# A change to a kernel

A Trainium2 kernel in Tile for eight cores. Each change is traced through the code before it is run; then its result is given, and at the end why.

## The inputs

From the reference program:

~~~python
kernel_name = 'mk_xattn_ffn_d1_seqx_r8_7d4d0a'
~~~

The reference program's inputs, by name, type and shape, before any split over the cores:

~~~text
x: bfloat16 [32, 128, 128]
ctx_1024: bfloat16 [32, 128, 128]
L0_xattn_W_qkv: bfloat16 [128, 3072]
L0_xattn_W_out: bfloat16 [1024, 128]
L0_xattn_b_out: bfloat16 [128]
L0_ffn_Wg: bfloat16 [16, 128]
L0_ffn_bg: bfloat16 [16]
L0_ffn_Wgu: bfloat16 [16, 128, 256]
L0_ffn_bgu: bfloat16 [16, 256]
L0_ffn_Wd: bfloat16 [16, 128, 128]
L0_ffn_bd: bfloat16 [16, 128]
~~~

## The kernel

This version passes the check below.

~~~python
import concourse.bass as bass
from concourse import mybir
from concourse.libnrt import CoreAddress, get_dma_mask_from_physical, logical_to_physical_core_id
F32 = mybir.dt.float32
BF = mybir.dt.bfloat16
FH = mybir.dt.float16
ACT = mybir.ActivationFunctionType
ALU = mybir.AluOpType
AX = mybir.AxisListType
ENG = mybir.EngineType
B8 = ("core_a", "core_b", "hbm")
NB, NH, NE, T = 4, 16, 16, 512
NSEL = 4
CLIP_V = (0, 6, 11)
TORD = (0, 1)
PAIRS = (4, 7, 9, 12)
DVE_H = (8, 10, 13, 15)
SAFE_LO, SAFE_HI = 1e-16, 1e16
GMAX = 11.914 / (1.0 + 2.718281828459045 ** -11.914)
def input_shard_spec():
    return {"x": (B8, None, None), "ctx_1024": (B8, None, None)}
def kernel(tc, ins, outs):
    nc = tc.nc
    x, ctx = ins["x"], ins["ctx_1024"]
    out = outs[0]
    V, S, P, G = nc.vector, nc.scalar, nc.tensor, nc.gpsimd
    with tc.sbuf_pool(name="const", bufs=1) as cp, tc.sbuf_pool(name="work", bufs=3) as wp, \
            tc.sbuf_pool(name="slow", bufs=1) as fp, \
            tc.tile_pool(name="ps", bufs=1, space=bass.MemoryType.PSUM) as pp, \
            tc.manual_schedule(engines={ENG.PE, ENG.Activation, ENG.DVE, ENG.Pool}):
        def bank(dt=F32):
            return pp.tile([128, 512 if dt == F32 else 1024], dt, tag="bk", name="bk", bufs=6)
        def half():
            return bank(FH)
        x2t = [pp.tile([128, 4, 128], F32, name=f"x2t{k}") for k in range(2)]
        x2p = [x2t[b % 2][:, b // 2] for b in range(NB)]
        xt = cp.tile([128, NB, 128], BF, name="xt")
        ct = cp.tile([128, NB, 128], BF, name="ct")
        xc = cp.tile([128, NB, 128], BF, name="xc")
        wqkv = cp.tile([128, 3072], BF, name="wqkv")
        wout = cp.tile([128, 8, 128], BF, name="wout")
        wgu = cp.tile([128, NE, 256], BF, name="wgu")
        wd = cp.tile([128, NE, 128], BF, name="wd")
        sm = cp.tile([16, 128 + 256], BF, name="sm")
        bd = cp.tile([128, 128], BF, name="bd")
        brow = cp.tile([128, 128 + 16], BF, name="brow")
        wb = fp.tile([128, 6144], BF, tag="wqf", name="wb")[:, 0:4096].rearrange("p (e f) -> p e f", e=NE)
        wgu2 = cp.tile([128, NE, 256], FH, name="wgu2")
        bgs = cp.tile([16, 256], FH, name="bgs")
        bgc = cp.tile([16, 1], BF, name="bgc")
        wg0 = cp.tile([16, 1], F32, name="wg0")
        wgd = cp.tile([16, 128], F32, name="wgd")
        whl = cp.tile([16, 2, 128], FH, name="whl")
        xn2 = cp.tile([128, NB, 128], FH, name="xn2")
        W = ins["L0_xattn_W_qkv"]
        S.preload_act_table_set("natural_log_exp_and_others")
        idh = cp.tile([128, 128], FH, name="idh")
        idb = cp.tile([128, 128], BF, name="idb")
        one0 = cp.tile([128, 128], BF, name="one0")
        epsr = cp.tile([128, 1], F32, name="epsr")
        v = cp.tile([128, NB, NH, 65], FH, name="v")
        sel = cp.tile([128, NSEL, 128], FH, name="sel")
        cwT = cp.tile([128, T], FH, name="cwT")
        wz = cp.tile([128, T], BF, name="wz")
        V.memset(wz[:], 0.0)
        V.memset(idh[:], 0.0)
        V.memset(epsr[:], 1e-5)
        V.memset(brow[:], 0.0)
        V.memset(bd[:], 0.0)
        V.memset(one0[:], 0.0)
        V.memset(one0[0:1], 1.0)
        onec = cp.tile([128, 1], BF, name="onec")
        nc.sync.dma_start(out=xc[:], in_=x[:, :, :].rearrange("b p d -> (b p) d").rearrange("(p j) d -> p j d", j=NB))
        S.dma_start(out=ct[:], in_=ctx[:, :, :].rearrange("b p d -> (b p) d").rearrange("(p j) d -> p j d", j=NB))
        nc.sync.dma_start(out=wqkv[:, 1024:2048], in_=W[:, 1024:2048])
        S.dma_start(out=wqkv[:, 2048:3072], in_=W[:, 2048:3072])
        nc.sync.dma_start(out=wqkv[:, 0:1024], in_=W[:, 0:1024])
        nc.sync.dma_start(out=xt[:], in_=x[:, :, :].rearrange("b p d -> p b d"))
        nc.sync.dma_start(out=wout[:], in_=ins["L0_xattn_W_out"][:, :].rearrange("(c p) d -> p c d", p=128))
        nc.sync.dma_start(out=sm[:, 0:128], in_=ins["L0_ffn_Wg"][:, :])
        nc.sync.dma_start(out=sm[:, 128:384], in_=ins["L0_ffn_bgu"][:, :])
        nc.sync.dma_start(out=brow[0:1, 0:128], in_=ins["L0_xattn_b_out"][:].unsqueeze(0))
        nc.sync.dma_start(out=brow[0:1, 128:144], in_=ins["L0_ffn_bg"][:].unsqueeze(0))
        nc.sync.dma_start(out=bd[0:16], in_=ins["L0_ffn_bd"][:, :])
        nc.sync.dma_start(out=bgc[:], in_=ins["L0_ffn_bg"][:].unsqueeze(1))
        nc.sync.dma_start(out=wgu[:], in_=ins["L0_ffn_Wgu"][:, :, :].rearrange("e h f -> h e f"))
        nc.sync.dma_start(out=wb, in_=ins["L0_ffn_Wgu"][:, 0, :].unsqueeze(0).to_broadcast([128, NE, 256]))
        nc.sync.dma_start(out=wd[:], in_=ins["L0_ffn_Wd"][:, :, :].rearrange("e f h -> f e h"))
        G.affine_select(out=idh[:], in_=idh[:], pattern=[[-1, 128]], compare_op=ALU.not_equal,
                        fill=1.0, base=0, channel_multiplier=1)
        V.tensor_copy(idb[:], idh[:])
        G.memset(onec[:], 1.0)
        G.memset(v[:, :, :, 64:65], 1.0)
        pw = bank()
        for i in range(5):
            P.matmul(pw[:], wz[:, 0:128], wz[:], start=True, stop=True)
        xl = [xc[:, b] for b in range(NB)]
        xl2 = x2p
        rsall = cp.tile([128, 2, NB], F32, name="rsall")
        mvall = cp.tile([128, 2, NB, 2], F32, name="mvall")
        def ln_stats(src, bs, k):
            st = wp.tile([128, NB, 6], F32, name="st")
            for b in bs:
                V.bn_stats(out=st[:, b], in_=src[b])
            for b in bs:
                V.bn_aggr(out=mvall[:, k, b], in_=st[:, b])
        def ln_rstd(bs, k):
            s = slice(bs[0], bs[-1] + 1)
            lv = wp.tile([128, NB], F32, name="lv")
            S.activation(lv[:, s], mvall[:, k, s, 1], ACT.Ln, bias=epsr[:])
            S.activation(rsall[:, k, s], lv[:, s], ACT.Exp, scale=-0.5)
        def ln_apply(dst, src, b, k, eng):
            eng.tensor_scalar(out=dst[:, b, k:128], in0=src[b][:, k:128], scalar1=mvall[:, k, b, 0:1], scalar2=rsall[:, k, b:b + 1],
                              op0=ALU.subtract, op1=ALU.mult)
        xn = cp.tile([128, NB, 128], FH, name="xn")
        cT = cp.tile([128, T], BF, name="cT")
        xnT = cp.tile([128, T], FH, name="xnT")
        kT = cp.tile([128, 8, T], FH, name="kT")
        qT = cp.tile([128, 8, T], FH, name="qT")
        def cp_to(eng, o, i):
            if eng == "A":
                S.copy(o, i)
            else:
                V.tensor_copy(o, i)
        def proj(kind, j, eng):
            for i in range(len(eng)):
                p = bank()
                if kind == "v":
                    P.matmul(p[:], cT[:, j * 128:(j + 1) * 128], wqkv[:, 2048 + i * 512:2048 + (i + 1) * 512], start=True, stop=True)
                    cp_to(eng[i], v[:, j, i * 8:i * 8 + 8, 0:64], p[:].rearrange("p (h d) -> p h d", d=64))
                    continue
                dst, base, rhs = (kT, 1024, cT) if kind == "k" else (qT, 0, xnT)
                P.matmul(p[:], wqkv[:, base + (j + i) * 128:base + (j + i + 1) * 128], rhs[:], start=True, stop=True)
                cp_to(eng[i], dst[:, j + i], p[:])
        ln_stats(xl, [0, 1], 0)
        ln_rstd([0, 1], 0)
        p = bank(BF)
        for b in range(NB):
            P.transpose(p[:, b * 128:(b + 1) * 128], ct[:, b], idb[:])
        S.copy(cT[:].rearrange("d (p j) -> d p j", j=NB), p[:, 0:T].rearrange("d (j p) -> d p j", j=NB))
        ln_stats(xl, [2, 3], 0)
        ln_rstd([2, 3], 0)
        for w in (512, 128, 128):
            P.matmul(pw[:, 0:w], wz[:, 0:128], wz[:, 0:w], start=True, stop=True)
        ln_apply(xn, xl, 0, 0, V)
        ln_apply(xn, xl, 1, 0, V)
        ln_apply(xn, xl, 2, 0, V)
        ln_apply(xn, xl, 3, 0, V)
        px = [bank(FH), bank(FH)]
        xv = xnT[:].rearrange("d (p j) -> d p j", j=NB)
        proj("k", 0, "A")
        for b in range(2):
            P.transpose(px[0][:, b * 128:(b + 1) * 128], xn[:, b], idh[:])
        V.tensor_copy(xv[:, :, 0:2], px[0][:, 0:256].rearrange("d (j p) -> d p j", j=2))
        proj("k", 1, "A")
        for b in range(2, 4):
            P.transpose(px[1][:, (b - 2) * 128:(b - 1) * 128], xn[:, b], idh[:])
        V.tensor_copy(xv[:, :, 2:4], px[1][:, 0:256].rearrange("d (j p) -> d p j", j=2))
        proj("k", 2, "AV")
        proj("q", 0, "VA")
        proj("v", 0, "AV")
        proj("q", 2, "VA")
        proj("k", 4, "AV")
        proj("q", 4, "VA")
        G.memset(cwT[:], 0.0)
        G.memset(sel[:], 0.0)
        G.affine_select(out=sel[:], in_=sel[:], pattern=[[-1, NSEL], [0, 128]], compare_op=ALU.not_equal,
                        fill=1.0, base=0, channel_multiplier=1)
        bdh = cp.tile([128, 128], FH, name="bdh")
        G.memset(xn2[:, :, 0:1], 1.0)
        G.tensor_copy(wg0[:], sm[:, 0:1])
        G.tensor_scalar(out=wgd[:], in0=sm[:, 0:128], scalar1=wg0[:], scalar2=None, op0=ALU.subtract)
        G.tensor_copy(wgd[:, 0:1], bgc[:])
        G.tensor_copy(whl[:, 0], wgd[:])
        G.tensor_tensor(out=whl[:, 1], in0=wgd[:], in1=whl[:, 0], op=ALU.subtract)
        G.tensor_copy(bgs[:, 0:256:2], sm[:, 128:384:2])
        G.tensor_scalar(out=bgs[:, 1:256:2], in0=sm[:, 129:384:2], scalar1=1.0, scalar2=None, op0=ALU.add)
        for e in range(0, NE, 2):
            G.tensor_tensor(out=wgu2[:, e:e + 2], in0=wgu[:, e:e + 2], in1=wb[:, e:e + 2], op=ALU.subtract)
        nc.sync.dma_start(out=wgu2[0:1], in_=bgs[:])
        rcall = cp.tile([128, NB, NH], F32, name="rcall")
        pd, et, ot, oTt, pot, ptt, pl = {}, {}, {}, {}, {}, {}, {}
        def hb(n):
            return n % 2, n // 2
        def rcv(n, a):
            hf, b = hb(n)
            return rcall[:, b, hf * 8 + a * 4:hf * 8 + a * 4 + 4]
        def dots(n):
            hf, b = hb(n)
            bs = slice(b * 128, (b + 1) * 128)
            pd[n] = [bank(), bank()]
            for i in range(8):
                r = slice((i % 2) * 64, (i % 2) * 64 + 64)
                j = hf * 4 + i // 2
                P.matmul(pd[n][i % 2][:, (i // 2) * 128:(i // 2 + 1) * 128], kT[r, j, bs], qT[r, j, bs], start=True, stop=True)
        def expo(n):
            et[n] = [wp.tile([128, 4, 128], BF, name=f"e{a}") for a in range(2)]
            for a in range(2):
                S.activation(et[n][a][:].rearrange("p h q -> p (h q)"), pd[n][a][:], ACT.Exp, scale=0.125)
        def av(n, a):
            hf, b = hb(n)
            pot[n, a] = bank()
            for i in range(4):
                P.matmul(pot[n, a][:, i * 65:i * 65 + 65], et[n][a][:, i], v[:, b, hf * 8 + 2 * i + a], start=True, stop=True)
        def pov(n, a):
            return pot[n, a][:, 0:260].rearrange("p (h d) -> p h d", d=65)
        def rec(n, a):
            V.reciprocal(rcv(n, a), pov(n, a)[:, :, 64])
        def norm(n, a):
            if a == 0:
                ot[n] = wp.tile([128, 4, 2, 64], FH, name="o")
            V.tensor_tensor(out=ot[n][:, :, a], in0=pov(n, a)[:, :, 0:64], in1=rcv(n, a).unsqueeze(2).to_broadcast([128, 4, 64]), op=ALU.mult)
        def tr(n):
            of = ot[n][:].rearrange("p h a d -> p (h a d)")
            ptt[n] = half()
            for j in range(4):
                P.transpose(ptt[n][:, j * 128:(j + 1) * 128], of[:, j * 128:(j + 1) * 128], idh[:])
        def oev(n, eng):
            oTt[n] = wp.tile([128, 4, 128], FH, name="oT")
            cp_to(eng, oTt[n][:].rearrange("p j q -> p (j q)"), ptt[n][:, 0:512])
        def outp(n):
            hf, b = hb(n)
            for j in range(4):
                P.matmul(x2p[b], oTt[n][:, j], wout[:, hf * 4 + j], start=False, stop=False, skip_group_check=True)
        xn2T = cp.tile([128, T], FH, name="xn2T")
        wgh = cp.tile([128, 2, 16], FH, name="wgh")
        m8 = cp.tile([128, NB, 8], F32, name="m8")
        mid = cp.tile([128, NB], F32, name="mid")
        lg = cp.tile([128, NB, 16], F32, name="lg")
        mk = cp.tile([128, NB, 16], F32, name="mk")
        cw = cp.tile([128, NB, 16], FH, name="cw")
        def prep():
            pb = bank(FH)
            for k in range(2):
                P.transpose(pb[:, k * 16:k * 16 + 16], whl[:, k], idh[0:16, 0:16])
            V.tensor_copy(wgh[:].rearrange("p k e -> p (k e)"), pb[:, 0:32])
        def x2init():
            G.tensor_scalar(out=bdh[:], in0=bd[:], scalar1=1.702, scalar2=None, op0=ALU.mult)
            for b in range(NB):
                P.matmul(x2p[b], idb[:], xt[:, b], start=(b < 2), stop=False, skip_group_check=True)
                P.matmul(x2p[b], one0[:], brow[:, 0:128], start=False, stop=False, skip_group_check=True)
            P.matmul(x2t[0][:, 2], wz[:, 0:128], wz[:, 0:128], start=False, stop=False, skip_group_check=True)
        def warm(k):
            for i in range(k):
                P.matmul(x2t[0][:, 2], wz[:, 0:128], wz[:, 0:128], start=False, stop=False, skip_group_check=True)
        def warmb(k):
            w = bank()
            for i in range(k):
                P.matmul(w[:, 0:128], wz[:, 0:128], wz[:, 0:128], start=True, stop=True)
        def xn2tr(b):
            ptt["x", b] = half()
            P.transpose(ptt["x", b][:, 0:128], xn2[:, b], idh[:])
        def xn2ev(b, eng="V"):
            cp_to(eng, xn2T[:, b * 128:(b + 1) * 128], ptt["x", b][:, 0:128])
        def logits(b):
            pl[b] = bank()
            P.matmul(pl[b][:, 0:16], xn2T[:, b * 128:(b + 1) * 128], wgh[:, 0], start=True, stop=False)
            P.matmul(pl[b][:, 0:16], xn2T[:, b * 128:(b + 1) * 128], wgh[:, 1], start=False, stop=True)
        ls = cp.tile([128, NB, 16], F32, name="ls")
        def top2(b, copy=True):
            V.max(out=m8[:, b], in_=pl[b][:, 0:16])
            if copy:
                V.tensor_copy(ls[:, b], pl[b][:, 0:16])
        def route(b):
            m = [m8[:, b, k:k + 1].to_broadcast([128, 16]) for k in range(2)]
            G.tensor_tensor(out=lg[:, b], in0=ls[:, b], in1=m[0], op=ALU.subtract)
            G.tensor_tensor(out=ls[:, b], in0=ls[:, b], in1=m[1], op=ALU.subtract)
            G.tensor_scalar(out=mk[:, b], in0=ls[:, b], scalar1=0.0, scalar2=None, op0=ALU.is_ge)
            G.tensor_tensor(out=lg[:, b], in0=lg[:, b], in1=ls[:, b], op=ALU.add)
        def route_v(b):
            L = pl[b][:, 0:16]
            V.tensor_tensor(out=mid[:, b:b + 1], in0=m8[:, b, 0:1], in1=m8[:, b, 1:2], op=ALU.add)
            V.tensor_scalar(out=mk[:, b], in0=L, scalar1=m8[:, b, 1:2], scalar2=None, op0=ALU.is_ge)
            V.tensor_scalar(out=lg[:, b], in0=L, scalar1=2.0, scalar2=mid[:, b:b + 1], op0=ALU.mult, op1=ALU.subtract)
        good = cp.tile([128, 68], BF, name="good")
        chk = cp.tile([128, 68], BF, name="chk")
        flg = cp.tile([1, 1], mybir.dt.int32, name="flg")
        def goodness(o, w, src):
            G.tensor_scalar(out=good[:, o:o + w], in0=src, scalar1=SAFE_LO, scalar2=None, op0=ALU.is_ge)
            G.tensor_scalar(out=chk[:, o:o + w], in0=src, scalar1=SAFE_HI, scalar2=None, op0=ALU.is_le)
        extra = {-2: [("k", 6, "AV"), ("q", 6, "VA"), ("v", 1, "AV")], -1: [("v", 2, "AV"), ("v", 3, "VA")]}
        for n in range(-2, 6):
            if n + 2 < 8:
                dots(n + 2)
                expo(n + 2)
            if n in (3, 5):
                ln_rstd([(n - 3) // 2], 1)
            for kind, j, eng in extra.get(n, []):
                proj(kind, j, eng)
            if n == -1:
                x2init()
            if 0 <= n + 1 < 8:
                for a in range(2):
                    av(n + 1, a)
                rec(n + 1, 0)
                rec(n + 1, 1)
            if 0 <= n:
                tr(n)
                oev(n, "V" if n in (3, 5) else "A")
            if 0 <= n + 1 < 8:
                norm(n + 1, 0)
                norm(n + 1, 1)
            if 0 <= n - 1:
                outp(n - 1)
            if n == 0:
                prep()
            if n == 4:
                xn2tr(0)
                xn2ev(0)
            if n == 5:
                logits(0)
            if n == 3:
                ln_apply(xn2, xl2, 0, 1, V)
            if n in (2, 4):
                ln_stats(xl2, [(n - 2) // 2], 1)
        av(7, 0)
        av(7, 1)
        outp(5)
        warmb(4)
        tr(6)
        oev(6, "A")
        rec(7, 0)
        rec(7, 1)
        norm(7, 0)
        norm(7, 1)
        tr(7)
        st = wp.tile([128, NB, 6], F32, name="st")
        V.bn_stats(out=st[:, 2], in_=x2p[2])
        outp(6)
        V.bn_aggr(out=mvall[:, 1, 2], in_=st[:, 2])
        ln_rstd([2], 1)
        oev(7, "V")
        goodness(0, 64, rcall[:].rearrange("p b h -> p (b h)"))
        warmb(4)
        outp(7)
        top2(0)
        ln_apply(xn2, xl2, 2, 1, V)
        route(0)
        V.bn_stats(out=st[:, 3], in_=x2p[3])
        xn2tr(2)
        xn2ev(2, "A")
        warmb(5)
        V.bn_aggr(out=mvall[:, 1, 3], in_=st[:, 3])
        ln_rstd([3], 1)
        ln_apply(xn2, xl2, 1, 1, V)
        logits(2)
        top2(2)
        xn2tr(1)
        warmb(4)
        xn2ev(1, "A")
        S.preload_act_table_set("silu_and_others")
        ln_apply(xn2, xl2, 3, 1, V)
        xn2tr(3)
        route(2)
        logits(1)
        warmb(4)
        xn2ev(3)
        top2(1, False)
        route_v(1)
        goodness(64, 4, rsall[:, 1])
        G.tensor_tensor(out=good[:], in0=chk[:], in1=good[:], op=ALU.mult)
        logits(3)
        pgs, ss, us, ht, pcs, scs, rs = {}, {}, {}, {}, {}, {}, {}
        def paired(i):
            return i in PAIRS or i - 1 in PAIRS
        def slot(d, i, dt, name, bufs):
            if i in d:
                return d[i]
            if not paired(i):
                d[i] = wp.tile([128, T], dt, name=name, bufs=bufs)[:]
            else:
                k = i if i in PAIRS else i - 1
                t = wp.tile([128, 2, T], dt, name=name + "2", bufs=min(bufs, 4))
                d[k], d[k + 1], d["p", k] = t[:, 0], t[:, 1], t[:].rearrange("p k t -> p (k t)")
            return d[i]
        def gu(i, then=None):
            pgs[i] = [bank()]
            if then is not None:
                pcs[then] = bank()[:]
            pgs[i].append(bank())
            for k in range(2):
                P.matmul(pgs[i][k][:], wgu2[:, i, k:256:2], xn2T[:], start=True, stop=True)
        def silu(i):
            S.activation(slot(ss, i, BF, "s", 4), pgs[i][0][:], ACT.Silu, scale=1.702)
        def relu(i):
            if i not in CLIP_V:
                S.copy(slot(rs, i, FH, "r", 3), pgs[i][1][:])
        def up_clip(i):
            V.tensor_scalar(out=slot(us, i, BF, "u", 6), in0=pgs[i][1][:], scalar1=8.0, scalar2=-6.0, op0=ALU.min, op1=ALU.max)
        def selmm(i):
            if i < NSEL:
                if i not in pcs:
                    pcs[i] = bank()[:]
                P.matmul(pcs[i], sel[:, i], cwT[:], start=True, stop=True)
        def cwspread():
            for e in range(NSEL, NE):
                if paired(e):
                    if e in PAIRS:
                        pcb = cp.tile([128, 2, T], FH, name=f"pcb{e}")
                        pcs["p", e] = pcb[:].rearrange("p k t -> p (k t)")
                    pcs[e] = pcb[:, int(e not in PAIRS)]
                else:
                    pcs[e] = cp.tile([128, T], FH, name=f"pcb{e}")[:]
                nc.sync.dma_start(out=pcs[e], in_=cwT[e:e + 1].unsqueeze(1).to_broadcast([1, 128, T]))
        late = []
        def flush():
            while late:
                m = late.pop()
                V.tensor_tensor(out=ht[m][:], in0=scs[m], in1=us[m], op=ALU.mult)
        def pre(i):
            slot(scs, i, BF, "sc", 6)
            V.tensor_scalar(out=ss[i], in0=ss[i], scalar1=GMAX, scalar2=None, op0=ALU.min)
            if i not in CLIP_V:
                V.tensor_scalar(out=slot(us, i, BF, "u", 6), in0=rs[i], scalar1=8.0, scalar2=-6.0, op0=ALU.min, op1=ALU.max)
            G.tensor_tensor(out=scs[i], in0=ss[i], in1=us[i], op=ALU.mult)
        def dve(i):
            if i in PAIRS:
                return
            if i in TORD:
                ht[i] = wp.tile([128, T], BF, name="h", bufs=8)
                V.tensor_tensor(out=ht[i][:], in0=scs[i], in1=pcs[i], op=ALU.mult)
                return
            k = ("p", i - 1) if paired(i) else i
            slot(us, i, BF, "u", 6)
            slot(scs, i, BF, "sc", 6)
            for m in ((i - 1, i) if paired(i) else (i,)):
                ht[m] = wp.tile([128, T], BF, name="h", bufs=8)
            if i < NSEL:
                V.scalar_tensor_tensor(out=scs[k], in0=ss[k], scalar=GMAX, in1=pcs[k], op0=ALU.min, op1=ALU.mult)
            else:
                V.tensor_scalar(out=ss[k], in0=ss[k], scalar1=GMAX, scalar2=None, op0=ALU.min)
            flush()
            if i == NE - 1:
                V.tensor_tensor(out=scs[k], in0=ss[k], in1=pcs[k], op=ALU.mult)
            if i not in CLIP_V:
                V.tensor_scalar(out=us[k], in0=rs[k], scalar1=8.0, scalar2=-6.0, op0=ALU.min, op1=ALU.max)
            elif i:
                if i > 1:
                    up_clip(i)
            if NSEL <= i < NE - 1:
                V.tensor_tensor(out=scs[k], in0=ss[k], in1=pcs[k], op=ALU.mult)
            for m in ((i - 1, i) if paired(i) else (i,)):
                if m in DVE_H:
                    late.append(m)
                else:
                    G.tensor_tensor(out=ht[m][:], in0=scs[m], in1=us[m], op=ALU.mult)
        def down(i):
            for b in range(NB):
                P.matmul(x2p[b], ht[i][:, b * 128:(b + 1) * 128], wd[:, i], start=False, stop=(i == NE - 1),
                         skip_group_check=True)
        def check():
            nonlocal pf
            pf = bank()
            P.matmul(pf[0:1, 0:68], onec[:], good[:], start=True, stop=True)
        pf = None
        def fallback():
            def f32(name, shape, src, eng):
                t = fp.tile(shape, F32, name=name)
                eng.tensor_copy(t[:], src)
                return t
            def bk():
                return pp.tile([128, 512], F32, tag="bk", name="bk", bufs=6)
            idf = f32("idf", [128, 128], idh[:], V)
            wqf = fp.tile([128, 3072], F32, tag="wqf", name="wqf")
            V.tensor_copy(wqf[:], wqkv[:])
            wof = f32("wof", [128, 8, 128], wout[:], V)
            pb = pp.tile([128, 1024], BF, tag="bk", name="bk", bufs=6)
            P.transpose(pb[:, 0:16], sm[:, 0:128], idb[0:16, 0:16])
            P.transpose(pb[:, 16:32], sm[:, 128:384:2], idb[0:16, 0:16])
            P.transpose(pb[:, 32:48], sm[:, 129:384:2], idb[0:16, 0:16])
            wgf = f32("wgf", [128, 16], pb[:, 0:16], V)
            bs17 = fp.tile([128, 16], F32, name="bs17")
            bu1 = fp.tile([128, 16], F32, name="bu1")
            V.tensor_scalar(out=bs17[:], in0=pb[:, 16:32], scalar1=1.702, scalar2=None, op0=ALU.mult)
            V.tensor_scalar(out=bu1[:], in0=pb[:, 32:48], scalar1=1.0, scalar2=None, op0=ALU.add)
            x2f = fp.tile([128, NB, 128], F32, name="x2f")
            xfT = fp.tile([128, T], F32, name="xfT")
            cfT = fp.tile([128, T], F32, name="cfT")
            for j in range(NB):
                for dst in (xfT, cfT):
                    f = fp.tile([128, 128], F32, name="f", bufs=2)
                    if dst is xfT:
                        V.tensor_scalar(out=f[:], in0=xc[:, j], scalar1=mvall[:, 0, j, 0:1], scalar2=rsall[:, 0, j:j + 1],
                                        op0=ALU.subtract, op1=ALU.mult)
                    else:
                        V.tensor_copy(f[:], ct[:, j])
                    p = bk()
                    P.transpose(p[:, 0:128], f[:], idf[:])
                    V.tensor_copy(dst[:].rearrange("d (p j) -> d j p", j=NB)[:, j], p[:, 0:128])
            for b in range(NB):
                two = [xfT[:, b * 128:(b + 1) * 128], cfT[:, b * 128:(b + 1) * 128]]
                qk = fp.tile([128, 2, 8, 128], F32, name="qk")
                for w in range(2):
                    for j in range(8):
                        p = bk()
                        P.matmul(p[:, 0:128], wqf[:, w * 1024 + j * 128:w * 1024 + j * 128 + 128], two[w], start=True, stop=True)
                        V.tensor_copy(qk[:, w, j], p[:, 0:128])
                vf = fp.tile([128, 1024], F32, name="vf")
                for i in range(2):
                    p = bk()
                    P.matmul(p[:], two[1], wqf[:, 2048 + i * 512:2560 + i * 512], start=True, stop=True)
                    V.tensor_copy(vf[:, i * 512:(i + 1) * 512], p[:])
                of = fp.tile([128, 1024], F32, name="of")
                mx = fp.tile([128, NH], F32, name="mx")
                su = fp.tile([128, NH], F32, name="su")
                for h in range(NH):
                    r = slice((h % 2) * 64, (h % 2) * 64 + 64)
                    p = bk()
                    P.matmul(p[:, 0:128], qk[r, 0, h // 2], qk[r, 1, h // 2], start=True, stop=True)
                    V.tensor_reduce(out=mx[:, h:h + 1], in_=p[:, 0:128], axis=AX.X, op=ALU.max)
                    V.tensor_scalar(out=mx[:, h:h + 1], in0=mx[:, h:h + 1], scalar1=-0.125, scalar2=None, op0=ALU.mult)
                    ef = fp.tile([128, 128], F32, name="f", bufs=2)
                    S.activation(ef[:], p[:, 0:128], ACT.Exp, scale=0.125, bias=mx[:, h:h + 1])
                    V.tensor_reduce(out=su[:, h:h + 1], in_=ef[:], axis=AX.X, op=ALU.add)
                    V.reciprocal(su[:, h:h + 1], su[:, h:h + 1])
                    p = bk()
                    P.transpose(p[:, 0:128], ef[:], idf[:])
                    eT = fp.tile([128, 128], F32, name="eT", bufs=2)
                    V.tensor_copy(eT[:], p[:, 0:128])
                    p = bk()
                    P.matmul(p[:, 0:64], eT[:], vf[:, h * 64:h * 64 + 64], start=True, stop=True)
                    V.tensor_scalar(out=of[:, h * 64:h * 64 + 64], in0=p[:, 0:64], scalar1=su[:, h:h + 1], scalar2=None, op0=ALU.mult)
                oT = fp.tile([128, 8, 128], F32, name="oTf")
                for j in range(8):
                    p = bk()
                    P.transpose(p[:, 0:128], of[:, j * 128:(j + 1) * 128], idf[:])
                    V.tensor_copy(oT[:, j], p[:, 0:128])
                p = bk()
                for j in range(8):
                    P.matmul(p[:, 0:128], oT[:, j], wof[:, j], start=(j == 0), stop=(j == 7))
                V.tensor_tensor(out=x2f[:, b], in0=p[:, 0:128], in1=xt[:, b], op=ALU.add)
                p = bk()
                P.matmul(p[:, 0:128], one0[:], brow[:, 0:128], start=True, stop=True)
                V.tensor_tensor(out=x2f[:, b], in0=p[:, 0:128], in1=x2f[:, b], op=ALU.add)
                st = fp.tile([128, 6], F32, name="stf")
                mv = fp.tile([128, 2], F32, name="mvf")
                V.bn_stats(out=st[:], in_=x2f[:, b])
                V.bn_aggr(out=mv[:], in_=st[:])
                S.activation(mv[:, 1:2], mv[:, 1:2], ACT.Ln, bias=epsr[:])
                S.activation(mv[:, 1:2], mv[:, 1:2], ACT.Exp, scale=-0.5)
                f = fp.tile([128, 128], F32, name="f", bufs=2)
                V.tensor_scalar(out=f[:], in0=x2f[:, b], scalar1=mv[:, 0:1], scalar2=mv[:, 1:2], op0=ALU.subtract, op1=ALU.mult)
                p = bk()
                P.transpose(p[:, 0:128], f[:], idf[:])
                fT = fp.tile([128, 128], F32, name="fT", bufs=2)
                V.tensor_copy(fT[:], p[:, 0:128])
                V.tensor_copy(xn2T[:, b * 128:(b + 1) * 128], p[:, 0:128])
                p = bk()
                P.matmul(p[:, 0:16], fT[:], wgf[:], start=True, stop=True)
                V.tensor_copy(lg[:, b], p[:, 0:16])
                p = bk()
                P.matmul(p[:, 0:16], one0[:], brow[:, 128:144], start=True, stop=True)
                V.tensor_tensor(out=lg[:, b], in0=p[:, 0:16], in1=lg[:, b], op=ALU.add)
                V.max(out=m8[:, b], in_=lg[:, b])
                V.tensor_scalar(out=mk[:, b], in0=lg[:, b], scalar1=m8[:, b, 1:2], scalar2=None, op0=ALU.is_ge)
                V.tensor_scalar(out=lg[:, b], in0=lg[:, b], scalar1=m8[:, b, 0:1], scalar2=None, op0=ALU.subtract)
                S.activation(lg[:, b], lg[:, b], ACT.Exp)
                V.tensor_tensor(out=mk[:, b], in0=mk[:, b], in1=lg[:, b], op=ALU.mult)
                V.tensor_reduce(out=mid[:, b:b + 1], in_=mk[:, b], axis=AX.X, op=ALU.add)
                V.reciprocal(mid[:, b:b + 1], mid[:, b:b + 1])
                V.tensor_scalar(out=cw[:, b], in0=mk[:, b], scalar1=mid[:, b:b + 1], scalar2=1.0 / 1.702, op0=ALU.mult, op1=ALU.mult)
                pt = pp.tile([128, 1024], FH, tag="bk", name="bk", bufs=6)
                P.transpose(pt[0:16, 0:128], cw[:, b], idh[:])
                V.tensor_copy(cwT[0:16, b * 128:(b + 1) * 128], pt[0:16, 0:128])
            for e in range(NE):
                p = bk()
                P.matmul(p[:], wgu[:, e, 0:256:2], xn2T[:], start=True, stop=True)
                sf = fp.tile([128, T], F32, name="sf")
                S.activation(sf[:], p[:], ACT.Silu, scale=1.702, bias=bs17[:, e:e + 1])
                V.tensor_scalar(out=sf[:], in0=sf[:], scalar1=GMAX, scalar2=None, op0=ALU.min)
                p = bk()
                P.matmul(p[:], wgu[:, e, 1:256:2], xn2T[:], start=True, stop=True)
                uf = fp.tile([128, T], F32, name="uf")
                V.tensor_scalar(out=uf[:], in0=p[:], scalar1=bu1[:, e:e + 1], scalar2=8.0, op0=ALU.add, op1=ALU.min)
                V.tensor_scalar(out=uf[:], in0=uf[:], scalar1=-6.0, scalar2=None, op0=ALU.max)
                V.tensor_tensor(out=uf[:], in0=uf[:], in1=sf[:], op=ALU.mult)
                p = bk()
                P.matmul(p[:], idh[:, e:e + 1].to_broadcast([128, 128]), cwT[:], start=True, stop=True)
                hf = fp.tile([128, T], BF, name="hf")
                V.tensor_tensor(out=hf[:], in0=p[:], in1=uf[:], op=ALU.mult)
                for b in range(NB):
                    P.matmul(x2p[b], hf[:, b * 128:(b + 1) * 128], wd[:, e], start=(e == 0 and b < 2), stop=False, skip_group_check=True)
            for b in range(NB):
                P.matmul(x2p[b], cwT[:, b * 128:(b + 1) * 128], bdh[:], start=False, stop=(b >= 2), skip_group_check=True)
                V.tensor_tensor(out=mine[:, b * 128:(b + 1) * 128], in0=x2p[b], in1=x2f[:, b], op=ALU.add)
        th = cp.tile([128, NB, 16], F32, name="th")
        def cwf(lo, hi):
            S.activation(th[:, lo:hi], lg[:, lo:hi], ACT.Tanh, scale=0.5)
            V.scalar_tensor_tensor(out=cw[:, lo:hi], in0=th[:, lo:hi], scalar=1.0, in1=mk[:, lo:hi], op0=ALU.add, op1=ALU.mult)
        def cwev(lo, hi):
            for b in range(lo, hi):
                P.transpose(pcw[0:16, b * 128:(b + 1) * 128], cw[:, b], idh[:])
            V.tensor_scalar(out=cwT[0:16, lo * 128:hi * 128], in0=pcw[0:16, lo * 128:hi * 128], scalar1=0.5 / 1.702, scalar2=None, op0=ALU.mult)
        gu(0)
        silu(0)
        gu(1)
        pcw = half()
        top2(3, False)
        route_v(3)
        cwf(0, 4)
        silu(1)
        relu(1)
        up_clip(0)
        gu(2)
        silu(2)
        relu(2)
        pre(0)
        cwev(0, 4)
        cwspread()
        selmm(2)
        gu(3)
        silu(3)
        relu(3)
        pre(1)
        selmm(0)
        dve(2)
        selmm(3)
        gu(4)
        silu(4)
        relu(4)
        dve(0)
        dve(3)
        selmm(1)
        gu(5)
        silu(5)
        relu(5)
        dve(1)
        gu(6)
        for b in range(NB):
            P.matmul(x2p[b], cwT[:, b * 128:(b + 1) * 128], bdh[:], start=False, stop=False, skip_group_check=True)
        check()
        for i in range(4, NE):
            dve(i)
            if i + 2 < NE:
                silu(i + 2)
                relu(i + 2)
            if i + 3 < NE:
                gu(i + 3)
            if i >= 13:
                warm(6)
            if i >= 4:
                down(i - 4)
            if i == 5:
                V.tensor_reduce(out=flg[:], in_=pf[0:1, 0:68], axis=AX.X, op=ALU.min)
        flush()
        down(NE - 4)
        down(NE - 3)
        flag = nc.values_load(flg[:], engines=(ENG.PE, ENG.Activation, ENG.DVE), min_val=0, max_val=128)
        down(NE - 2)
        down(NE - 1)
        mine = cp.tile([128, T], BF, name="mine")
        for k in range(2):
            cp_to("VA"[k], mine[:].rearrange("p (h k d) -> p k h d", k=2, d=128)[:, k], x2t[k][:, 0:2])
        with tc.If(flag != 128, preferred_fallthrough_block=False):
            fallback()
        GRP = ((1, 2, 3), (4, 5), (6, 7))
        every = [nc.dram_tensor(f"every{k}", [len(g), NB, 128, 128], BF) for k, g in enumerate(GRP)]
        for i in range(2):
            (nc.sync, S)[i].dma_start(out=out[2 * i:2 * i + 2].rearrange("b p d -> p b d"),
                                      in_=mine[:].rearrange("p (b d) -> p b d", b=NB)[:, 2 * i:2 * i + 2])
        with tc.collective(replica_groups=[list(range(8))], shared_outs=[e[:] for e in every], sems=3) as cc:
            for arm in tc.SwitchCoreId([ENG.Pool, ENG.SP, ENG.Activation], n=256):
                rank = arm.logical % 8
                to = [logical_to_physical_core_id(arm.logical - rank + r, arm.node_id_4) for r in range(8)]
                masks = [get_dma_mask_from_physical(q, to[0]) for q in to]
                if rank:
                    dst = CoreAddress.from_physical(to[0])
                    k = [rank in g for g in GRP].index(True)
                    cc.remote_dma(every[k][rank - GRP[k][0]].rearrange("b p d -> p b d"), mine[:].rearrange("p (b d) -> p b d", b=NB),
                                  remote_sem=cc.sems[k], pid=dst.pnc, routing_id=dst.rid, dma_engine_mask=masks[rank])
                else:
                    cc.wait_entry_barrier(synchronizes=[e[:] for e in every])
                    for k, g in enumerate(GRP):
                        cc.wait_inc(cc.sems[k], sum(bin(masks[r]).count("1") for r in g), acquire=[every[k][:]])
                        (nc.sync, S, nc.sync)[k].dma_start(
                            out=out[4 * g[0]:4 * g[-1] + 4].rearrange("b p d -> (b p d)").rearrange("(k n) -> k n", n=2048),
                            in_=every[k][:].rearrange("r b p d -> (r b p d)").rearrange("(k n) -> k n", n=2048))
~~~

## The check

Each version is built for the chip and then run in the instruction-level simulator with its race detector on. The run must end, and the outputs must be finite and agree with the reference within bounds. A version can fail by a data race, a semaphore race, a deadlock, NaN or inf, wrong values, a read of memory that it has not written, or a refusal by the build. The simulator fills memory that was never written with NaN and refuses most reads of bytes that still belong to an earlier tile. Tile gives a tile its slot at its first write; tiles of one tag take their slots in the order in which the code first writes them, while other ready work may be reordered; a deadlock over slots is found when the kernel is built.

## Change 1, to the kernel above

~~~diff
--- before.py
+++ after.py
@@ -11,7 +11,7 @@
 B8 = ("core_a", "core_b", "hbm")
 NB, NH, NE, T = 4, 16, 16, 512
 NSEL = 4
-CLIP_V = (0, 6, 11)
+CLIP_V = (0, 8)
 TORD = (0, 1)
 PAIRS = (4, 7, 9, 12)
 DVE_H = (8, 10, 13, 15)
~~~

### Trace

1. The diff has one hunk: `CLIP_V` goes from `(0, 6, 11)` to `(0, 8)`. It is read in `relu` (the ACT copy into `rs`, tags "r"/"r2"), in `pre`, and in `dve` (which clip fills `us`, tags "u"/"u2"). No shape, semaphore or bank declaration changes. Experts 6 and 11 leave the set and expert 8 enters it.

2. Pair membership. `PAIRS = (4, 7, 9, 12)` and `paired(i)` is `i in PAIRS or i - 1 in PAIRS`. The pairs are therefore (4,5), (7,8), (9,10), (12,13). Experts 0–3, 6, 11, 14 and 15 stand alone. The old members 0, 6 and 11 all stood alone; the new member 8 is the second half of pair 7.

3. Experts 6 and 11: is `rs` now written before it is read? `relu(6)` runs in trip i=4 and issues `S.copy(slot(rs, 6, FH, "r", 3), pgs[6][1][:])`. `dve(6)` in trip 6 takes `if i not in CLIP_V`, with k=6, and clips `rs[6]` into `us[6]`. `relu(11)` runs in trip 9 and `dve(11)` in trip 11. Tag "r" now holds tiles for 1, 2, 3, 6, 11, 14, 15 on three slots. The tile for 6 takes the slot of 1, which `pre(1)` has read. The tile for 11 takes that of 2, read in `dve(2)`. 14 and 15 follow 3 and 6, both already consumed. Both experts are sound: an ACT copy from PSUM followed by a DVE clip from SBUF.

4. Expert 0: `pre(0)` still skips its clip, and `up_clip(0)` is called explicitly before it. Expert 1 still reads `rs[1]`. Nothing moves here.

5. Pair 7, the ACT side. Trip i=5 calls `relu(7)`: 7 is outside `CLIP_V`, so an "r2" tile is made and its half 0 is filled. Trip i=6 calls `relu(8)`: 8 is in `CLIP_V`, so nothing is written and half 1 of that tile stays empty. Does anything read that empty half? The only pair-wide read is `in0=rs[k]` in `dve`, under `if i not in CLIP_V`, and that is not taken for 8. The missing `rs[8]` is harmless.

6. Pair 7, the DVE side. `dve(7)` returns at `if i in PAIRS`. `dve(8)` sets k=("p", 7), and `slot(us, 8, BF, "u", 6)` makes one `[128, 2, T]` tile with `us[7] = t[:, 0]` and `us[8] = t[:, 1]`. The clip of `ss[k]` covers both halves. Then `elif i:` with `i > 1` calls `up_clip(8)`, whose output is `slot(us, 8, ...)`, that is `t[:, 1]` alone, from `pgs[8][1]`. Who writes `us[7]`? `up_clip(7)` is called nowhere; the explicit call is `up_clip(0)` only. `pre` is called for 0 and 1. The pair-wide `out=us[k]` lies in the branch not taken. So `us[7]`, 512 bf16 per partition, has no writer.

7. Is that half read? After `scs[k] = ss[k] * pcs[k]`, the loop `for m in ((i - 1, i) if paired(i) else (i,))` visits m=7 and m=8. `DVE_H = (8, 10, 13, 15)` lacks 7, so `G.tensor_tensor(out=ht[m][:], in0=scs[m], in1=us[m], op=ALU.mult)` runs with `in1=us[7]`. m=8 goes to `late` and `flush` reads the written `us[8]`. The GpSimd read hits bytes no instruction filled.

8. Could older bytes stand there? "u2" has `bufs=min(6, 4)` = 4 slots, and pairs 4, 7, 9, 12 make four tiles. The tile for pair 7 is the second of that tag, so it is in a slot not previously used, in a pool that stays open. The half is still in its never-written state, which the simulator fills with NaN. If execution went on, `ht[7]` would be NaN, and `down(7)` would accumulate it into every `x2p[b]` and so into `mine`.

9. PSUM neighbours: `pgs[8][1]` is now released by the DVE clip in trip 8 instead of the ACT copy in trip 6. Tag "bk" has six slots; `gu(9)` and `gu(10)` come in trips 6 and 7 and, with `gu(8)`, fill at most six. `gu(11)` comes after `dve(8)` in trip 8. The clip waits only for `gu(8)`, already issued, so no cycle forms. A DVE read of PSUM with a bf16 SBUF output is legal: the Trainium skill's PSUM page lets VectorE read PSUM in any dtype, and the 4-byte restriction is on writes to PSUM.

10. Weighing. The single fault is the unwritten `us[7]` half, read on every schedule by the GpSimd multiply of expert 7. The read comes before any NaN could reach an output, so the forecast is a read of never-written memory, with NaN as its nearest alternative name.

Verdict before the run: it reads memory that it has not written, or goes out of bounds (chance of passing: 2 in 100).

### Result

The version read memory that it had not written, or went out of bounds.

~~~text
concourse.bass_interp.WorkerFailure: Worker process crashed during simulation: 1 (exit code 1), 2 (exit code 1), 3 (exit code 1), 4 (exit code 1), 5 (exit code 1), 6 (exit code 1), 7 (exit code 1), 8 (exit code 1)
Worker 1 raised RuntimeError: Attempt to read data for sbuf tensor u2_940 (id: 139) accessed memory that's uninitialized
(The other workers' errors are in this exception's `raised`, and on stderr.)
~~~

## Trying a fix

Steps 6 and 7 already found this fault. The message's uninitialized tensor `u2_940` (id 139) bears the name of tag "u2", under which `us[7]` and `us[8]` share a tile; worker 1 reports it and all eight exit with code 1. The repair supplies `us[7]` from the filled `rs[7]`, keeping `CLIP_V = (0, 8)`.

~~~diff
--- before.py
+++ after.py
@@ -436,4 +436,6 @@
                 V.tensor_scalar(out=us[k], in0=rs[k], scalar1=8.0, scalar2=-6.0, op0=ALU.min, op1=ALU.max)
             elif i:
+                if paired(i):
+                    V.tensor_scalar(out=us[i - 1], in0=rs[i - 1], scalar1=8.0, scalar2=-6.0, op0=ALU.min, op1=ALU.max)
                 if i > 1:
                     up_clip(i)
~~~

The added clip fills half 0 of the "u2" tile from half 0 of the "r2" tile, which `relu(7)` wrote, and `up_clip(8)` fills half 1. No tile or byte is added. The risk is the longer hold of `pgs[8][1]`: experts 8, 9 and 10 occupy all six "bk" slots, but `dve(8)` precedes `gu(11)` and waits on none of its matmuls, so no cycle is expected. Both multiplies then read written halves, which weighs strongly for a pass. Chance of passing: 94 in 100.

The patched version passed the check.

The run confirms that with `us[7]` clipped from `rs[7]` the change passes; the patched version was not run on a chip. The patch cures the fault and keeps `CLIP_V = (0, 8)`. It gives up the single pair-wide clip for pair 7. `dve` still does not handle a pair whose first member is in `CLIP_V`: if the second member is not listed, the pair-wide clip would read an unwritten `rs` half, and if both are listed, no `rs` tile is made and `rs[i - 1]` has no entry.

## Why change 1 failed

The deciding rule comes from the code: a tile shared by a pair and consumed for both members needs a writer for each half, and a clip of one member supplies only one. Before the change 0, 6 and 11 were all unpaired, so the pair-wide clip filled every "u2" tile.

A chip would be harmed (not run): by the code, stale SBUF bytes would enter `ht[7]`, then `x2p` and the output.

The trace in hindsight. Step 6 decided it by asking who writes `us[7]` once `up_clip(8)` replaces the pair-wide clip; step 7 found the reader. Step 8 recounts correctly: four "u2" tiles on min(6, 4) = 4 slots, so pair 7 had no earlier tenant.

Step 9 also holds: `gu(8)`, `gu(9)` and `gu(10)` hold at most six banks, and `gu(11)` follows `dve(8)`. The crash came during simulation, so the build, which finds a deadlock over slots, had passed. The patched version still clips `pgs[8][1]` in `dve(8)` and passed, so the longer hold of that bank closed no cycle. The first result settled the doubt between a refused read and NaN in an output, and the pass shows that it hid no second fault.

To carry over. When a per-expert list such as `CLIP_V` changes, check each new member against `PAIRS`: if it selects a path that writes one half of a shared tile, find the writer of the other half before its reader.
